# Value projection and its PSUM evacuation moved one group ahead in the window-attention pipeline

A Trainium2 kernel in raw Bass, reviewed for correctness before it was run.

## The reference

~~~python
import numpy as np
import jax
import jax.numpy as jnp
def _softmax(x, axis=-1):
    return jax.nn.softmax(x, axis=axis)
def _gelu(x):
    return jax.nn.gelu(x, approximate=True)
def _silu(x):
    return jax.nn.silu(x)
def _sigmoid(x):
    return jax.nn.sigmoid(x)
def _layernorm(x, axis=-1, eps=1e-05):
    m = jnp.mean(x, axis=axis, keepdims=True)
    v = jnp.var(x, axis=axis, keepdims=True)
    return (x - m) / jnp.sqrt(v + eps)
def _scatter_add(tgt, idx, src, axis=0):
    return tgt.at[idx].add(src)
def _segment_sum(src, seg, n):
    return jax.ops.segment_sum(src, seg, n)
kernel_name = 'mk_conv_preact_d2_conv_nchw256_r2_c597e8'
def setup_inputs(seed: int=0):
    np.random.seed(seed)
    _w = jnp.asarray
    def _rec_inputs():
        import jax
        import jax.numpy as jnp
        _gk = jax.random.key(seed)
        x = -8.268e-05 + 0.9999 * jax.random.normal(jax.random.fold_in(_gk, 1), (4, 128, 112, 112), jnp.float32)
        return x
    x = _rec_inputs()
    def _L0_conv_setup():
        import jax, jax.numpy as jnp
        import numpy as np
        WIN = 8
        HEADS = 8
        LN_EPS = 1e-05
        key = jax.random.key(seed)
        ks = jax.random.split(key, 4)
        B, C, H, W = (4, 128, 112, 112)
        x = jax.random.normal(ks[0], (B, C, H, W), jnp.float32)
        ln_gamma = jnp.ones((C,), jnp.float32)
        ln_beta = jnp.zeros((C,), jnp.float32)
        s_in = float(np.sqrt(6.0 / (C + 3 * C)))
        w_qkv = jax.random.uniform(ks[1], (3 * C, C), jnp.float32, -s_in, s_in)
        b_qkv = jnp.zeros((3 * C,), jnp.float32)
        s_out = float(np.sqrt(6.0 / (C + C)))
        w_out = jax.random.uniform(ks[2], (C, C), jnp.float32, -s_out, s_out)
        b_out = jnp.zeros((C,), jnp.float32)
        return {'x': x, 'ln_gamma': ln_gamma, 'ln_beta': ln_beta, 'w_qkv': w_qkv, 'b_qkv': b_qkv, 'w_out': w_out, 'b_out': b_out}
    _L0_conv_all = _L0_conv_setup()
    _L0_conv_in = {k: v for k, v in _L0_conv_all.items() if k in ('ln_gamma', 'ln_beta', 'w_qkv', 'b_qkv', 'w_out', 'b_out')}
    del _L0_conv_all
    def _L1_conv_setup():
        import jax, jax.numpy as jnp
        import numpy as np
        B, C, H, W = (8, 128, 32, 32)
        NH = 8
        CM = 1024
        EPS = 1e-05
        def _repbn(x, g, b, m, v, alpha):
            bn = (x - m) * jax.lax.rsqrt(v + EPS) * g + b
            return bn + alpha * x
        key = jax.random.key(seed)
        ks = jax.random.split(key, 16)
        n = lambda k, s: jax.random.normal(k, s, dtype=jnp.float32) * 0.02
        return {'x': jax.random.normal(ks[0], (B, C, H, W), dtype=jnp.float32), 'Wqkv': n(ks[1], (C, 3 * C)), 'bqkv': n(ks[2], (3 * C,)), 'dw_w': n(ks[3], (C, 1, 3, 3)), 'dw_b': n(ks[4], (C,)), 'Wproj': n(ks[5], (C, C)), 'bproj': n(ks[6], (C,)), 'bn1_g': jnp.ones((C,), jnp.float32), 'bn1_b': jnp.zeros((C,), jnp.float32), 'bn1_m': n(ks[7], (C,)), 'bn1_v': jax.random.uniform(ks[8], (C,), dtype=jnp.float32) + 0.5, 'alpha1': jnp.ones((1,), jnp.float32), 'Wfc1': n(ks[9], (C, CM)), 'bfc1': n(ks[10], (CM,)), 'Wfc2': n(ks[11], (CM, C)), 'bfc2': n(ks[12], (C,)), 'bn2_g': jnp.ones((C,), jnp.float32), 'bn2_b': jnp.zeros((C,), jnp.float32), 'bn2_m': n(ks[13], (C,)), 'bn2_v': jax.random.uniform(ks[14], (C,), dtype=jnp.float32) + 0.5, 'alpha2': jnp.ones((1,), jnp.float32)}
    _L1_conv_all = _L1_conv_setup()
    _L1_conv_in = {k: v for k, v in _L1_conv_all.items() if k in ('Wqkv', 'bqkv', 'dw_w', 'dw_b', 'Wproj', 'bproj', 'bn1_g', 'bn1_b', 'bn1_m', 'bn1_v', 'alpha1', 'Wfc1', 'bfc1', 'Wfc2', 'bfc2', 'bn2_g', 'bn2_b', 'bn2_m', 'bn2_v', 'alpha2')}
    del _L1_conv_all
    return {'x': x, 'L0_conv_ln_gamma': _L0_conv_in['ln_gamma'], 'L0_conv_ln_beta': _L0_conv_in['ln_beta'], 'L0_conv_w_qkv': _L0_conv_in['w_qkv'], 'L0_conv_b_qkv': _L0_conv_in['b_qkv'], 'L0_conv_w_out': _L0_conv_in['w_out'], 'L0_conv_b_out': _L0_conv_in['b_out'], 'L1_conv_Wqkv': _L1_conv_in['Wqkv'], 'L1_conv_bqkv': _L1_conv_in['bqkv'], 'L1_conv_dw_w': _L1_conv_in['dw_w'], 'L1_conv_dw_b': _L1_conv_in['dw_b'], 'L1_conv_Wproj': _L1_conv_in['Wproj'], 'L1_conv_bproj': _L1_conv_in['bproj'], 'L1_conv_bn1_g': _L1_conv_in['bn1_g'], 'L1_conv_bn1_b': _L1_conv_in['bn1_b'], 'L1_conv_bn1_m': _L1_conv_in['bn1_m'], 'L1_conv_bn1_v': _L1_conv_in['bn1_v'], 'L1_conv_alpha1': _L1_conv_in['alpha1'], 'L1_conv_Wfc1': _L1_conv_in['Wfc1'], 'L1_conv_bfc1': _L1_conv_in['bfc1'], 'L1_conv_Wfc2': _L1_conv_in['Wfc2'], 'L1_conv_bfc2': _L1_conv_in['bfc2'], 'L1_conv_bn2_g': _L1_conv_in['bn2_g'], 'L1_conv_bn2_b': _L1_conv_in['bn2_b'], 'L1_conv_bn2_m': _L1_conv_in['bn2_m'], 'L1_conv_bn2_v': _L1_conv_in['bn2_v'], 'L1_conv_alpha2': _L1_conv_in['alpha2']}
def reference(x, L0_conv_ln_gamma, L0_conv_ln_beta, L0_conv_w_qkv, L0_conv_b_qkv, L0_conv_w_out, L0_conv_b_out, L1_conv_Wqkv, L1_conv_bqkv, L1_conv_dw_w, L1_conv_dw_b, L1_conv_Wproj, L1_conv_bproj, L1_conv_bn1_g, L1_conv_bn1_b, L1_conv_bn1_m, L1_conv_bn1_v, L1_conv_alpha1, L1_conv_Wfc1, L1_conv_bfc1, L1_conv_Wfc2, L1_conv_bfc2, L1_conv_bn2_g, L1_conv_bn2_b, L1_conv_bn2_m, L1_conv_bn2_v, L1_conv_alpha2):
    import jax
    import jax.numpy as jnp
    def _L0_conv_ref(x, ln_gamma, ln_beta, w_qkv, b_qkv, w_out, b_out):
        import jax, jax.numpy as jnp
        import numpy as np
        WIN = 8
        HEADS = 8
        LN_EPS = 1e-05
        B, C, H, W = x.shape
        w = WIN
        h = HEADS
        d = C // h
        T = w * w
        xb = jnp.transpose(x, (0, 2, 3, 1))
        win = xb.reshape(B, H // w, w, W // w, w, C)
        win = win.transpose(0, 1, 3, 2, 4, 5).reshape(-1, T, C)
        mu = jnp.mean(win, axis=-1, keepdims=True)
        var = jnp.var(win, axis=-1, keepdims=True)
        xn = (win - mu) * jax.lax.rsqrt(var + LN_EPS) * ln_gamma + ln_beta
        qkv = xn @ w_qkv.T + b_qkv
        q, k, v = jnp.split(qkv, 3, axis=-1)
        def to_heads(t):
            return t.reshape(t.shape[0], T, h, d).transpose(0, 2, 1, 3)
        q, k, v = (to_heads(q), to_heads(k), to_heads(v))
        scale = 1.0 / np.sqrt(d)
        scores = jnp.einsum('nhqd,nhkd->nhqk', q * scale, k)
        attn = jax.nn.softmax(scores, axis=-1)
        o = jnp.einsum('nhqk,nhkd->nhqd', attn, v)
        o = o.transpose(0, 2, 1, 3).reshape(-1, T, C)
        o = o @ w_out.T + b_out
        out = o.reshape(B, H // w, W // w, w, w, C)
        out = out.transpose(0, 1, 3, 2, 4, 5).reshape(B, H, W, C)
        return jnp.transpose(out, (0, 3, 1, 2))
    def _L1_conv_ref(x, Wqkv, bqkv, dw_w, dw_b, Wproj, bproj, bn1_g, bn1_b, bn1_m, bn1_v, alpha1, Wfc1, bfc1, Wfc2, bfc2, bn2_g, bn2_b, bn2_m, bn2_v, alpha2):
        import jax, jax.numpy as jnp
        import numpy as np
        B, C, H, W = (8, 128, 32, 32)
        NH = 8
        CM = 1024
        EPS = 1e-05
        def _repbn(x, g, b, m, v, alpha):
            bn = (x - m) * jax.lax.rsqrt(v + EPS) * g + b
            return bn + alpha * x
        b, c, h, w = x.shape
        n = h * w
        hd = c // NH
        scale = hd ** (-0.5)
        t = x.reshape(b, c, n).transpose(0, 2, 1)
        qkv = (t @ Wqkv + bqkv).reshape(b, n, 3, NH, hd).transpose(2, 0, 3, 1, 4)
        q, k, v = (qkv[0], qkv[1], qkv[2])
        q = jax.nn.relu(q) * scale
        k = jax.nn.relu(k)
        ctx = jnp.einsum('bhnd,bhne->bhde', k, v)
        out = jnp.einsum('bhnd,bhde->bhne', q, ctx)
        out = out.transpose(0, 2, 1, 3).reshape(b, n, c)
        img = out.transpose(0, 2, 1).reshape(b, c, h, w)
        img = jax.lax.conv_general_dilated(img, dw_w, (1, 1), 'SAME', feature_group_count=c)
        img = img + dw_b[None, :, None, None]
        out = img.reshape(b, c, n).transpose(0, 2, 1)
        out = out @ Wproj + bproj
        t = _repbn(t + out, bn1_g, bn1_b, bn1_m, bn1_v, alpha1)
        ff = jax.nn.gelu(t @ Wfc1 + bfc1, approximate=False) @ Wfc2 + bfc2
        t = _repbn(t + ff, bn2_g, bn2_b, bn2_m, bn2_v, alpha2)
        return t.transpose(0, 2, 1).reshape(b, c, h, w)
    def _gn(v, G=32, eps=1e-05):
        B_, C_, H_, W_ = v.shape
        g = v.reshape(B_, G, C_ // G, H_, W_)
        m = jnp.mean(g, axis=(2, 3, 4), keepdims=True)
        s = jnp.var(g, axis=(2, 3, 4), keepdims=True)
        return ((g - m) / jnp.sqrt(s + eps)).reshape(v.shape)
    def _ln_c(v, eps=1e-06):
        m = jnp.mean(v, axis=1, keepdims=True)
        s = jnp.var(v, axis=1, keepdims=True)
        return (v - m) / jnp.sqrt(s + eps)
    def _ln_t(v, eps=1e-05):
        m = jnp.mean(v, axis=-1, keepdims=True)
        s = jnp.var(v, axis=-1, keepdims=True)
        return (v - m) / jnp.sqrt(s + eps)
    def _to_tokens(v):
        B_, C_, H_, W_ = v.shape
        return v.reshape(B_, C_, H_ * W_).transpose(0, 2, 1)
    def _from_tokens(t, like):
        B_, C_, H_, W_ = like.shape
        return t.transpose(0, 2, 1).reshape(B_, C_, H_, W_)
    x = x + _L0_conv_ref(_gn(x), L0_conv_ln_gamma, L0_conv_ln_beta, L0_conv_w_qkv, L0_conv_b_qkv, L0_conv_w_out, L0_conv_b_out)
    x = x + _L1_conv_ref(_gn(x), L1_conv_Wqkv, L1_conv_bqkv, L1_conv_dw_w, L1_conv_dw_b, L1_conv_Wproj, L1_conv_bproj, L1_conv_bn1_g, L1_conv_bn1_b, L1_conv_bn1_m, L1_conv_bn1_v, L1_conv_alpha1, L1_conv_Wfc1, L1_conv_bfc1, L1_conv_Wfc2, L1_conv_bfc2, L1_conv_bn2_g, L1_conv_bn2_b, L1_conv_bn2_m, L1_conv_bn2_v, L1_conv_alpha2)
    return x
_drawn_inputs = setup_inputs
def setup_inputs(seed=0):
    import zlib
    import numpy as np
    out = dict(_drawn_inputs(seed))
    spreads = {'L0_conv_ln_gamma': (1.0, 0.6),
     'L0_conv_ln_beta': (0.0, 0.1),
     'L0_conv_b_qkv': (0.0, 0.1),
     'L0_conv_b_out': (0.0, 0.1),
     'L1_conv_bn1_g': (1.0, 0.2),
     'L1_conv_bn1_b': (0.0, 0.1),
     'L1_conv_bn2_g': (1.0, 0.2),
     'L1_conv_bn2_b': (0.0, 0.398)}
    factors = {'L1_conv_dw_b': 8.0,
     'L1_conv_bproj': 3.263,
     'L1_conv_bn1_m': 6.448,
     'L1_conv_bfc1': 8.0,
     'L1_conv_bfc2': 7.736,
     'L1_conv_bn2_m': 8.0}
    for name, (base, spread) in spreads.items():
        noise = np.random.default_rng([zlib.crc32(name.encode()), seed]).standard_normal(out[name].shape)
        drawn = base * np.exp(spread * noise) if base else spread * noise
        out[name] = jnp.asarray(drawn.astype(out[name].dtype))
    for name, factor in factors.items():
        out[name] = (out[name] * factor).astype(out[name].dtype)
    return out
~~~

## The kernel before

This version passed the check below.

Parts that the change does not touch are left out, as marked.

~~~python
from contextlib import ExitStack
import numpy as np
import concourse.bass as bass
from concourse import mybir
F32 = mybir.dt.float32
BF16 = mybir.dt.bfloat16
F32R = mybir.dt.float32r
ALU = mybir.AluOpType
ACT = mybir.ActivationFunctionType
AX = mybir.AxisListType
P = 128
NIMG, C, H, W = 4, 128, 112, 112
HW = H * W
WIN, NH, HD = 8, 8, 16
STRIP_ROWS = WIN
STRIPS = H // STRIP_ROWS
STRIP = STRIP_ROWS * W
GROUP_PAIRS = (4, 3)
GROUP_FIRST = (0, 4)
GROUPS = 2 * STRIPS
QUADS = 4
VCOLS = 2 * (HD + 1)
BLOCK_ROWS = 4
BLOCK = BLOCK_ROWS * W
BLOCKS = H // BLOCK_ROWS
CM = 1024
NF = CM // P
QUADS_D = BLOCKS // 4
SPLIT_J = (0, 2, 3, 5)
NS = len(SPLIT_J)
WHOLE_J = tuple(j for j in range(NF) if j not in SPLIT_J)
FC1_BANKS = 4
FC2_LAG = 4
CTX_LAG = 2
QW = W + 2
RING = 4 * BLOCK_ROWS + 2
KV_CHUNKS = ((0, 2), (2, 2), (4, 2), (6, 1))
TAPS = [(dy, dx) for dy in range(3) for dx in range(3)]
NTAP = len(TAPS)
GN_EPS, LN_EPS, BN_EPS = 1e-5, 1e-5, 1e-5
VEC = ["gamma", "beta", "bq", "bk", "bout", "dwb", "bproj", "g1", "b1", "m1", "v1", "a1", "bfc2",
       "g2", "b2", "m2", "v2", "a2", "mask_lo", "mask_hi", "bv", "blq"]
NVEC = len(VEC)
WMATS = ["wq", "wk", "wv", "wout", "lwq", "lwk", "lwv", "wproj"]
CMATS = ["ident", "gmat", "cmask", "bias_lk", "bias_lv"]
def build(nc, x_d, vec_d, fc1b_d, dw_d, wm_d, cm_d, w1_d, w2_d, sel_d, out_d):
    with ExitStack() as ctx:
        def sb(name, shape, dt=F32, stack=ctx):
            return stack.enter_context(nc.sbuf_tensor(name, shape, dt))
        def sem(name):
            return ctx.enter_context(nc.semaphore(name))
# ... lines 52 to 85 left out
        PAR = ["bq_s", "bk_lo", "bk_hi", "s1", "B1", "cb", "s2", "B2", "r1", "r2", "K1", "K2"]
# ... lines 87 to 138 left out
        bank = [ctx.enter_context(nc.psum_tensor(f"bank{n}", [P, 512], F32)) for n in range(8)]
# ... lines 140 to 226 left out
        NCONST = 7 + QUADS
# ... lines 228 to 260 left out
        def ring_copies(u, prev, after):
            return ([(RING - 1, 0)] if u == 0 and prev else []) + \
                   ([(0, BLOCK_ROWS - 1)] if u == 3 and after else [])
        def value_blocks(gg):
            n = GROUP_PAIRS[gg]
# ... lines 266 to 313 left out
        def _(pool):
# ... lines 315 to 360 left out
            def step(G, s, gg, near):
                ng = 1 - gg
                if near(2):
                    ln_rstd(G + 2, gg)
                if near(1):
                    cast_k(G + 1, ng)
                if near(2):
                    xn_low(G + 2, gg)
                if near(-1):
                    residual(G - 1, s - ng, ng)
            def epilogue(G0):
                residual(G0 + GROUPS - 1, STRIPS - 1, 1)
            with pool.Fori(0, NIMG) as i:
# ... lines 374 to 380 left out
                                        ALU.subtract).then_inc(tstl_ready, 1)
                def residual_d(B, b, bb):
                    pool.wait_ge(wb_ready, B + 1)
                    hold(pool)
                    g.tensor_tensor(xw[:, bb, :], wb[:, bb, :], ximg[:, bass.ds(b * BLOCK, BLOCK)],
                                    ALU.add).then_inc(xw_ready, 1)
                def step_d(B, s, b, u, near):
                    if u == 0 and not near(4):
                        pool.wait_ge(tap_ready, (B + 1) * NTAP)
                        hold(pool)
                        g.memset(oring[:, 0, :], 0.0)
                        g.memset(oring[:, RING - 1, :], 0.0).then_inc(pad_ready, 1)
                    for k in range(NS):
                        pool.wait_ge(hh_ready, B * NS + k + 1)
                        g.tensor_tensor(hl[:, k, :], hf[:, k % 2, :], hh[:, k, :].bitcast(F32),
                                        ALU.subtract).then_inc(hl_ready, 1)
                    if near(1):
                        residual_d(B + 1, b + 1, (u + 1) % 2)
                residual_d(i * BLOCKS, 0, 0)
                block_loop(pool, i, step_d)
        @block.scalar
        def _(act):
            a = nc.scalar
            act.wait_ge(consts_loaded, 16 * NCONST)
            a.activation(w1s[0][:], w1f[:], ACT.Copy)
            for k, j in enumerate(SPLIT_J):
                a.activation(w2s[0][:, k, :], w2[:, j, :], ACT.Copy)
            a.activation(pws[0][:], wm[:, 0:2, :], ACT.Copy)
            a.activation(lws[0][:], wm[:, WMATS.index("lwq"):WMATS.index("lwq") + 4, :], ACT.Copy)\
                .then_inc(weights_hi, 1)
            act.wait_ge(par_ready, 1)
            def xn_evac(G, gg):
                n = P * GROUP_PAIRS[gg]
                act.wait_ge(xnt_mm, G + 1)
                a.activation(xn[:, gg, 0:n], bank[5][:, 0:n], ACT.Identity, bias=v("beta"),
                             scale=v("gamma"))
                a.activation(xns[0][:, gg, 0:n], bank[5][:, 0:n], ACT.Identity, bias=v("beta"),
                             scale=v("gamma")).then_inc(xn_ready, 1)
            def q_evac(G, gg):
                n = P * GROUP_PAIRS[gg]
                act.wait_ge(q_mm, G + 1)
                a.activation(qs[:, gg, 0:n // 64].rearrange("p w q -> p (w q)"), bank[6][:, 0:n], ACT.Identity,
                             bias=par_("bq_s"), scale=float(HD) ** -0.5).then_inc(q_ready, 1)
            def k_evac(G, gg):
                n = P * GROUP_PAIRS[gg]
                act.wait_ge(k_mm, G + 1)
                kp = bank[4][:, 0:n].rearrange("p (w k) -> p w k", k=64)
                a.activation(kx[:, gg, 0:n // 64, 0, :], kp, ACT.Identity, bias=par_("bk_lo"),
                             scale=v("mask_lo"))
                a.activation(kx[:, gg, 0:n // 64, 1, :], kp, ACT.Identity, bias=par_("bk_hi"),
                             scale=v("mask_hi")).then_inc(k_ready, 1)
            def v_evac(G, gg):
                act.wait_ge(v_mm, G + 1)
                for dst, src in value_blocks(gg):
                    m = a.activation(dst, src, ACT.Copy)
                m.then_inc(v_ready, 1)
            def exps(G, gg):
                n = P * GROUP_PAIRS[gg]
                act.wait_ge(st_mm, G + 1)
                for j in range(QUADS):
                    m = a.activation(prob[:, j, 0:n // 64].rearrange("p w q -> p (w q)"), bank[j][:, 0:n], ACT.Exp)
                m.then_inc(prob_ready, 1)
            def ot_evac(G, gg):
                n = P * GROUP_PAIRS[gg]
                act.wait_ge(ot_mm, G + 1)
                a.activation(ot[:, gg, 0:n], bank[6][:, 0:n], ACT.Identity, bias=v("bv")).then_inc(ot_ready, 1)
            def ob_evac(G, gg, reuse):
                n = P * GROUP_PAIRS[gg]
                act.wait_ge(out_mm, G + 1)
                if reuse:
                    act.wait_ge(x1_ready, G - 1)
                a.activation(ob[:, gg, 0:n], bank[4][:, 0:n], ACT.Identity, bias=v("bout"))\
                    .then_inc(ob_ready, 1)
            def prologue(G):
                xn_evac(G, 0)
                q_evac(G, 0)
                k_evac(G, 0)
                xn_evac(G + 1, 1)
            def step(G, s, gg, near):
                ng = 1 - gg
                if near(1):
                    q_evac(G + 1, ng)
                    k_evac(G + 1, ng)
                if near(-1):
                    ot_evac(G - 1, ng)
                exps(G, gg)
                if gg == 1:
                    v_evac(G, gg)
                if near(-1):
                    ob_evac(G - 1, ng, near(-3))
                if near(2):
                    xn_evac(G + 2, gg)
            def epilogue(G0):
                ot_evac(G0 + GROUPS - 1, 1)
                ob_evac(G0 + GROUPS - 1, 1, True)
            with act.Fori(0, NIMG) as i:
                group_loop(act, i, step, prologue, epilogue)
                def high_strip(s, sp):
                    act.wait_ge(tfull_ready, i * STRIPS + s + 1)
                    a.activation(tsth[:, sp, :], tfull[:, sp, :], ACT.Copy).then_inc(tsth_ready, 1)
                def strip_c(s):
                    for cc, (_, n) in enumerate(KV_CHUNKS):
                        K = (i * STRIPS + s) * len(KV_CHUNKS) + cc
                        act.wait_ge(kv_ready, K + 1)
                        a.activation(krel[:, cc, 0:n, :], kv[:, cc, 0:n, 0, :], ACT.Relu)\
                            .then_inc(krel_ready, 1)
                high_strip(0, 0)
                with act.Fori(0, STRIPS // 2 - 1) as h:
                    high_strip(h * 2 + 1, 1)
                    strip_c(h * 2)
                    high_strip(h * 2 + 2, 0)
                    strip_c(h * 2 + 1)
                high_strip(STRIPS - 1, 1)
                strip_c(STRIPS - 2)
                strip_c(STRIPS - 1)
                def tb_high(B, bb):
                    act.wait_ge(tf_ready, B + 1)
                    a.activation(tbh[:, bb, :], tf[:, bb, :], ACT.Copy).then_inc(tbh_ready, 1)
                def q_high(B, bb, prev=True, n=4):
                    act.wait_ge(lq_mm, B + 1)
                    if prev:
                        act.wait_ge(ql_ready, B)
                    a.activation(qf[:], bank[n][:, 0:BLOCK], ACT.Relu, bias=v("blq"))
                    a.activation(qh[:, bb, :], bank[n][:, 0:BLOCK], ACT.Relu, bias=v("blq"))\
                        .then_inc(qh_ready, 1)
                def o_read(B, u, prev=True, after=True, n=4):
                    act.wait_ge(o_mm, B + 1)
                    rows = bank[n][:, 0:BLOCK].rearrange("p (r c) -> p r c", c=W)
                    for ring, row in ring_copies(u, prev, after):
                        a.activation(oring[:, ring, 1:W + 1], rows[:, row, :], ACT.Copy)
                    a.activation(oring[:, ring_rows(u), 1:W + 1], rows, ACT.Copy).then_inc(o_ready, 1)
                def dw_high(B):
                    act.wait_ge(tap_ready, (B + 1) * NTAP)
                    a.activation(dwh[:], bank[5][:, 0:BLOCK], ACT.Copy).then_inc(dwh_ready, 1)
                def scaled_x(B, b, bb):
                    a.activation(ub[:, bb, :], ximg[:, bass.ds(b * BLOCK, BLOCK)], ACT.Identity,
                                 bias=gpar[:, 1:2], scale=gpar[:, 0:1]).then_inc(u_ready, 1)
                def t1_high(B, bb):
                    act.wait_ge(t1_ready, B + 1)
                    a.activation(t1h[:, bb, :], t1[:, bb, :], ACT.Copy).then_inc(t1h_ready, 1)
                    a.activation(wb[:, bb, :], t1[:, bb, :], ACT.Identity, bias=par_("K2"),
                                 scale=par_("s2")).then_inc(wb_ready, 1)
                def hidden(B, j):
                    H = B * NF + j
                    act.wait_ge(h_mm, H + 1)
                    if j not in SPLIT_J:
                        a.activation(hw[:, WHOLE_J.index(j), :], bank[j % FC1_BANKS][:, 0:BLOCK], ACT.Gelu,
                                     bias=fc1b[:, j:j + 1]).then_inc(hf_ready, 1)
                        return
                    k = SPLIT_J.index(j)
                    if k >= 2:
                        act.wait_ge(hl_ready, B * NS + k - 1)
                    a.activation(hf[:, k % 2, :], bank[j % FC1_BANKS][:, 0:BLOCK], ACT.Gelu,
                                 bias=fc1b[:, j:j + 1]).then_inc(hf_ready, 1)
                    act.wait_ge(hf_ready, H + 1)
                    a.activation(hh[:, k, :], hf[:, k % 2, :], ACT.Copy).then_inc(hh_ready, 1)
                def step_d(B, s, b, u, near):
                    if near(1):
                        scaled_x(B + 1, b + 1, (u + 1) % 2)
                        dw_high(B + 1)
                    for j in range(NF):
                        hidden(B, j)
                        if j == 1 and near(4):
                            q_high(B + 4, u % 2)
                        if j == 2 and near(5):
                            tb_high(B + 5, (u + 1) % 2)
                        if j == 5 and near(1):
                            t1_high(B + 1, (u + 1) % 2)
                    if near(4):
# ... lines 550 to 568 left out
        def _(dve):
# ... lines 570 to 631 left out
                n = GROUP_PAIRS[gg]
                dve.wait_ge(lnst_ready, G + 1)
                hold(dve)
                for t in range(n):
                    m = d.bn_aggr(lnmv[:, gg, t, :], lnst[:, gg, t, :])
                m.then_inc(lnmv_ready, 1)
            def ln_norm(G, gg):
                n = GROUP_PAIRS[gg]
                dve.wait_ge(lnrs_ready, G + 1)
                for t in range(n):
                    m = d.tensor_scalar(xc[:, gg, P * t:P * t + P], bank[5][:, P * t:P * t + P],
                                        lnmv[:, gg, t, 0:1], lnrs[:, gg, t:t + 1], ALU.subtract, ALU.mult)
                m.then_inc(xc_ready, 1)
            def v_evac(G, gg):
                dve.wait_ge(v_mm, G + 1)
                for dst, src in value_blocks(gg):
                    m = d.tensor_copy(dst, src)
                m.then_inc(v_ready, 1)
            def cast_q(G, gg):
                n = GROUP_PAIRS[gg]
                dve.wait_ge(q_ready, G + 1)
                d.tensor_copy(q16[:, gg, 0:2 * n], qs[:, gg, 0:2 * n]).then_inc(q16_ready, 1)
            def maxima(G, gg):
                n = GROUP_PAIRS[gg]
                dve.wait_ge(smax_mm, G + 1)
                for j in range(QUADS):
                    m = d.tensor_reduce(mx[:, gg, 32 * j:32 * j + 2 * n],
                                        bank[j][:, 0:P * n].rearrange("p (e k) -> p e k", k=64), AX.X, ALU.max)
                m.then_inc(max_ready, 1)
            def mt_evac(G, gg):
                dve.wait_ge(mt_mm, G + 1)
                d.tensor_copy(mt16[:, gg, :], bank[7][:, 448:512].bitcast(BF16)).then_inc(mt_ready, 1)
            def normalise(G, gg, h):
                k = min(2, GROUP_PAIRS[gg] - 2 * h)
                dve.wait_ge(pv_mm, G * 2 + 1 + h)
                src = bank[6 + h][:, 0:k * QUADS * VCOLS].rearrange("p (t e c) -> p t e c", e=8, c=HD + 1)
                d.reciprocal(rden[:, gg, 2 * h:2 * h + k, :], src[:, :, :, HD]).then_inc(rden_ready, 1)
                dve.wait_ge(rden_ready, G * 2 + 1 + h)
                r = rden[:, gg, 2 * h:2 * h + k, :].unsqueeze(3).to_broadcast([P, k, 8, HD])
                dst = oh[:, gg, 2 * P * h:2 * P * h + P * k].rearrange("p (t e c) -> p t e c", e=8, c=HD)
                d.tensor_tensor(dst, src[:, :, :, 0:HD], r, ALU.mult).then_inc(oh_ready[h], 1)
            def prologue(G):
                gn_apply(G, 0, 0)
                gn_apply(G + 1, 0, 1)
                ln_stats(G, 0)
                ln_moments(G, 0)
                gn_apply(G + 2, 1, 0)
                ln_norm(G, 0)
                ln_stats(G + 1, 1)
                ln_moments(G + 1, 1)
                ln_norm(G + 1, 1)
                cast_q(G, 0)
            def strip_stats(s, G):
                dve.wait_ge(x1_ready, G)
                for h in range(2):
                    src = ximg[:, bass.ds(s * STRIP + h * BLOCK, BLOCK)]
                    m = d.bn_stats(gstats[:, bass.ds(s * 2 + h, 1), :].rearrange("p a c -> p (a c)"), src)
                return m
            def step(G, s, gg, near):
                ng = 1 - gg
                maxima(G, gg)
                if near(-1):
                    normalise(G - 1, ng, 0)
                mt_evac(G, gg)
                if near(2):
                    ln_stats(G + 2, gg)
                if near(-1):
                    normalise(G - 1, ng, 1)
                if near(2):
                    ln_moments(G + 2, gg)
                if near(3):
                    gn_apply(G + 3, s + 1 + gg, ng)
                if near(2):
                    ln_norm(G + 2, gg)
                if near(1):
                    cast_q(G + 1, ng)
                if gg == 0:
                    v_evac(G, gg)
                elif near(-2):
                    strip_stats(s - 1, G - 1)
            def epilogue(G0):
                normalise(G0 + GROUPS - 1, 1, 0)
                normalise(G0 + GROUPS - 1, 1, 1)
                strip_stats(STRIPS - 1, G0 + GROUPS).then_inc(gst_ready, 1)
            def loaded_stats(s):
                for h in range(2):
                    src = ximg[:, bass.ds(s * STRIP + h * BLOCK, BLOCK)]
                    m = d.bn_stats(gstats[:, bass.ds(s * 2 + h, 1), :].rearrange("p a c -> p (a c)"), src)
                return m
            for s in range(STRIPS):
                dve.wait_ge(x_loaded[s % 2], 16 * (s // 2 + 1))
                m = loaded_stats(s)
            m.then_inc(gst_ready, 1)
            def image(i, next_image):
                group_norm(i * 2)
                dve.wait_ge(gcoef_ready, i * 2 + 1)
                hold(dve)
                group_loop(dve, i, step, prologue, epilogue)
                group_norm(i * 2 + 1)
                dve.wait_ge(gcoef_ready, i * 2 + 2)
                hold(dve)
                def norm_strip(s, sp, reuse=True):
                    if reuse:
                        dve.wait_ge(tstl_ready, i * STRIPS + s - 1)
                    d.tensor_scalar(tfull[:, sp, :], ximg[:, bass.ds(s * STRIP, STRIP)], gcoef[:, 0:1],
                                    gcoef[:, 1:2], ALU.mult, ALU.add).then_inc(tfull_ready, 1)
                def strip_c(s):
                    for cc, (_, n) in enumerate(KV_CHUNKS):
                        dve.wait_ge(kv_mm, (i * STRIPS + s) * len(KV_CHUNKS) + cc + 1)
                        src = bank[2 + cc][:, 0:2 * P * n].rearrange("p (t c) -> p t c", c=2 * P)
                        bias = cm[:, CMATS.index("bias_lk"):CMATS.index("bias_lk") + 2, :]\
                            .rearrange("p (a b) c -> p a (b c)", a=1).to_broadcast([P, n, 2 * P])
                        d.tensor_tensor(kv[:, cc, 0:n].rearrange("p t b c -> p t (b c)"), src, bias,
                                        ALU.add).then_inc(kv_ready, 1)
                norm_strip(0, 0, False)
                norm_strip(1, 1, False)
                with dve.Fori(0, STRIPS // 2 - 1) as h:
                    for sp in range(2):
                        strip_c(h * 2 + sp)
                        norm_strip(h * 2 + sp + 2, sp)
                strip_c(STRIPS - 2)
                strip_c(STRIPS - 1)
                def norm_block(B, b, bb):
                    d.tensor_scalar(tf[:, bb, :], ximg[:, bass.ds(b * BLOCK, BLOCK)], gcoef[:, 0:1],
                                    gcoef[:, 1:2], ALU.mult, ALU.add).then_inc(tf_ready, 1)
                def tb_low(B, bb):
                    dve.wait_ge(tbh_ready, B + 1)
                    d.tensor_tensor(tbl[:, bb, :], tf[:, bb, :], tbh[:, bb, :].bitcast(F32), ALU.subtract)\
                        .then_inc(tbl_ready, 1)
                def q_low(B, bb):
                    dve.wait_ge(qh_ready, B + 1)
                    d.tensor_tensor(ql[:, bb, :], qf[:], qh[:, bb, :].bitcast(F32), ALU.subtract)\
                        .then_inc(ql_ready, 1)
                def taps(B, u, k0, k1, last, first=False):
                    acc = bank[5][:, 0:BLOCK].rearrange("p (r c) -> p r c", c=W)
                    for k in range(k0, k1):
                        dy, dx = TAPS[k]
                        if k == 0:
                            if not first:
                                dve.wait_ge(dwl_ready, B)
                            dve.wait_ge(o_ready, B + 1 if last else B + 2)
                            if last:
                                dve.wait_ge(pad_ready, i + 1)
                        else:
                            dve.wait_ge(tap_ready, B * NTAP + k)
                        src = oring[:, BLOCK_ROWS * u + dy:BLOCK_ROWS * (u + 1) + dy, dx:dx + W]
                        if k == 0:
                            m = d.tensor_scalar(acc, src, dw[:, k:k + 1], None, ALU.mult)
                        else:
                            m = d.scalar_tensor_tensor(acc, src, dw[:, k:k + 1], acc, ALU.mult, ALU.add)
                        m.then_inc(tap_ready, 1)
                def dw_low(B):
                    dve.wait_ge(dwh_ready, B + 1)
                    d.tensor_tensor(dwl[:], bank[5][:, 0:BLOCK], dwh[:].bitcast(F32), ALU.subtract)\
                        .then_inc(dwl_ready, 1)
# ... lines 787 to 806 left out
                def step_d(B, s, b, u, near):
# ... lines 808 to 827 left out
                    if near(2):
                        taps(B + 2, (u + 2) % 4, 7, NTAP, not near(3))
                    if next_image and u % 2 == 1 and near(-4):
                        next_stats(s - 2, u // 2)
                B0 = i * BLOCKS
# ... lines 833 to 871 left out
        def _(pe):
# ... lines 873 to 887 left out
                m.then_inc(xt_mm, 1)
            def ln_back(G, gg):
                pe.wait_ge(xc_ready, G + 1)
                for t in range(GROUP_PAIRS[gg]):
                    m = tr(bank[5][:, P * t:P * t + P], xc[:, gg, P * t:P * t + P], cmat("ident"))
                m.then_inc(xnt_mm, 1)
            def split_mm(out, w, x, start=True, stop=True):
                mm(out, w[0], x[0], start=start, stop=False)
                mm(out, w[1], x[0], start=False, stop=False)
                return mm(out, w[0], x[1], start=False, stop=stop)
            def project_k(G, gg):
                n = P * GROUP_PAIRS[gg]
                split_mm(bank[4][:, 0:n], [w[:, 1, :] for w in pws], [x[:, gg, 0:n] for x in xns])\
                    .then_inc(k_mm, 1)
            def project_q(G, gg):
                n = P * GROUP_PAIRS[gg]
                split_mm(bank[6][:, 0:n], [w[:, 0, :] for w in pws], [x[:, gg, 0:n] for x in xns])\
                    .then_inc(q_mm, 1)
            def project_v(G, gg):
                for t in range(GROUP_PAIRS[gg]):
                    c = slice(P * t, P * t + P)
                    m = mm(bank[7][:, c], xn[:, gg, c], wmat("wv"), start=True, stop=True)
                m.then_inc(v_mm, 1)
            def quad_rows(j):
                return slice(32 * j, 32 * j + 32)
            def score_rows(G, gg, reuse):
                pe.wait_ge(q16_ready, G + 1)
                pe.wait_ge(k16_ready, G + 1)
                if reuse:
                    pe.wait_ge(prob_ready, G)
                for w in range(2 * GROUP_PAIRS[gg]):
                    t, w2 = w // 2, w % 2
                    for j in range(QUADS):
                        m = mm(bank[j][64 * w2:64 * w2 + 64, P * t:P * t + P], q16[quad_rows(j), gg, w, :],
                               k16[quad_rows(j), gg, w, :, :].rearrange("p s k -> p (s k)"), start=True, stop=True)
                m.then_inc(smax_mm, 1)
            def transpose_maxima(G, gg):
                pe.wait_ge(max_ready, G + 1)
                tr(bank[7][:, 448:512].bitcast(BF16), mx[:, gg, :], ident16[:]).then_inc(mt_mm, 1)
            def score_cols(G, gg):
                pe.wait_ge(mt_ready, G + 1)
                for t in range(GROUP_PAIRS[gg]):
                    for j in range(QUADS):
                        mm(bank[j][:, P * t:P * t + P], sel16[quad_rows(j), t, :], mt16[quad_rows(j), gg, :],
                           start=(t == 0), stop=True, skip_group_check=True)
                for w in range(2 * GROUP_PAIRS[gg]):
                    for j in range(QUADS):
                        m = mm(bank[j][:, 64 * w:64 * w + 64],
                               kx[quad_rows(j), gg, w, :, :].rearrange("p s k -> p (s k)"),
                               qs[quad_rows(j), gg, w, :], start=False, stop=True, skip_group_check=True)
                m.then_inc(st_mm, 1)
            def attend(G, gg, h):
                for t in range(2 * h, min(2 * h + 2, GROUP_PAIRS[gg])):
                    for j in range(QUADS):
                        for w2 in range(2):
                            c = (t % 2) * QUADS * VCOLS + j * VCOLS
                            m = mm(bank[6 + h][64 * w2:64 * w2 + 64, c:c + VCOLS],
                                   prob[:, j, 2 * t + w2, :], vx[:, gg, 2 * t + w2, j, :], start=True, stop=True)
                m.then_inc(pv_mm, 1)
            def out_transpose(G, gg):
                pe.wait_ge(oh_ready[0], G + 1)
                pe.wait_ge(oh_ready[1], G + 1)
                for t in range(GROUP_PAIRS[gg]):
                    m = tr(bank[6][:, P * t:P * t + P], oh[:, gg, P * t:P * t + P], cmat("ident"))
                m.then_inc(ot_mm, 1)
            def out_project(G, gg):
                n = P * GROUP_PAIRS[gg]
                pe.wait_ge(ot_ready, G + 1)
                mm(bank[4][:, 0:n], wmat("wout"), ot[:, gg, 0:n], start=True, stop=True).then_inc(out_mm, 1)
            def prologue(G):
                ln_transpose(G, 0)
                ln_back(G, 0)
                pe.wait_ge(xn_ready, G + 1)
                ln_transpose(G + 1, 1)
                pe.wait_ge(xnl_ready, G + 1)
                project_k(G, 0)
                project_q(G, 0)
                ln_back(G + 1, 1)
            def step(G, s, gg, near):
                ng = 1 - gg
                score_rows(G, gg, near(-1))
                if near(-1):
                    pe.wait_ge(v_ready, G)
                    attend(G - 1, ng, 0)
                    attend(G - 1, ng, 1)
                if near(2):
                    pe.wait_ge(xn_ready, G + 2)
                    ln_transpose(G + 2, gg)
                transpose_maxima(G, gg)
                if near(1):
                    pe.wait_ge(xnl_ready, G + 2)
                    if near(-2):
                        pe.wait_ge(ob_ready, G - 1)
                    project_k(G + 1, ng)
                    if near(-1):
                        pe.wait_ge(oh_ready[0], G)
                    project_q(G + 1, ng)
                score_cols(G, gg)
                if near(-1):
                    if near(1):
                        pe.wait_ge(q_ready, G + 2)
                    out_transpose(G - 1, ng)
                project_v(G, gg)
                if near(-1):
                    if near(1):
                        pe.wait_ge(k_ready, G + 2)
                    out_project(G - 1, ng)
                if near(2):
                    ln_back(G + 2, gg)
            def epilogue(G0):
                G = G0 + GROUPS - 1
                pe.wait_ge(prob_ready, G + 1)
                pe.wait_ge(v_ready, G + 1)
                attend(G, 1, 0)
                attend(G, 1, 1)
                out_transpose(G, 1)
                pe.wait_ge(ob_ready, G)
                out_project(G, 1)
            with pe.Fori(0, NIMG) as i:
                group_norm(i * 2)
                group_loop(pe, i, step, prologue, epilogue)
                group_norm(i * 2 + 1)
                pe.wait_ge(ob_ready, (i + 1) * GROUPS)
                def lkv(s, sp, cc):
                    t0, n = KV_CHUNKS[cc]
                    for t in range(n):
                        c = slice(P * (t0 + t), P * (t0 + t) + P)
                        for k, (x, w) in enumerate(((tsth, lws[0]), (tsth, lws[1]), (tstl, lws[0]))):
                            if cc == 0 and t == 0 and k == 2:
                                pe.wait_ge(tstl_ready, i * STRIPS + s + 1)
                            m = mm(bank[2 + cc][:, 2 * P * t:2 * P * t + 2 * P], x[:, sp, c],
                                   w[:, 1:3, :].rearrange("p a b -> p (a b)"), start=(k == 0), stop=(k == 2))
                    m.then_inc(kv_mm, 1)
                def context(K, cc, first=False, last=False):
                    n = KV_CHUNKS[cc][1]
                    pe.wait_ge(krel_ready, K + 1)
                    for t in range(n):
                        m = mm(bank[6][:, 0:P], krel[:, cc, t, :], kv[:, cc, t, 1, :],
                               start=(first and t == 0), stop=(last and t == n - 1), skip_group_check=True)
                    m.then_inc(ctx_mm, 1)
                NK = len(KV_CHUNKS)
                def strip_c(s, sp, first):
                    pe.wait_ge(tsth_ready, i * STRIPS + s + 1)
                    for cc in range(NK):
                        lkv(s, sp, cc)
                        if cc >= CTX_LAG or not first:
                            context((i * STRIPS + s) * NK + cc - CTX_LAG, (cc - CTX_LAG) % NK,
                                    first=(first and cc == CTX_LAG))
                strip_c(0, 0, True)
                strip_c(1, 1, False)
                with pe.Fori(1, STRIPS // 2) as h:
                    for sp in range(2):
                        strip_c(h * 2 + sp, sp, False)
                for cc in range(NK - CTX_LAG, NK):
                    context((i + 1) * (STRIPS * NK) - NK + cc, cc, last=(cc == NK - 1))
                def lq(B, bb, n=4):
                    pe.wait_ge(tbh_ready, B + 1)
                    pe.wait_ge(tbl_ready, B + 1)
                    split_mm(bank[n][:, 0:BLOCK], [w[:, 0, :] for w in lws],
                             [tbh[:, bb, :], tbl[:, bb, :]]).then_inc(lq_mm, 1)
                def attention_out(B, bb, n=4):
                    pe.wait_ge(ql_ready, B + 1)
                    split_mm(bank[n][:, 0:BLOCK], [c[:] for c in ctxs], [qh[:, bb, :], ql[:, bb, :]])\
                        .then_inc(o_mm, 1)
                def project(B):
                    pe.wait_ge(dwl_ready, B + 1)
                    split_mm(bank[4][:, 0:BLOCK], [w[:, 3, :] for w in lws], [dwh[:], dwl[:]])\
                        .then_inc(proj_mm, 1)
                def fc1(B, bb, j):
                    if j >= FC1_BANKS:
                        pe.wait_ge(hf_ready, B * NF + j - FC1_BANKS + 1)
                    out = bank[j % FC1_BANKS][:, 0:BLOCK]
                    if j == 0:
                        pe.wait_ge(t1l_ready, B + 1)
                    split_mm(out, [x[:, P * j:P * j + P] for x in w1s], [t1h[:, bb, :], t1l[:, bb, :]])\
                        .then_inc(h_mm, 1)
                def fc2(B, bb, j):
                    out = bank[6 + bb][:, 0:BLOCK]
                    first, last = j == 0, j == NF - 1
                    if j in SPLIT_J:
# ... lines 1068 to 1076 left out
                def step_d(B, s, b, u, near):
                    bb = u % 2
                    for j in range(NF):
                        fc1(B, bb, j)
                        if j >= FC2_LAG:
                            fc2(B, bb, j - FC2_LAG)
                        if j == 1 and near(4):
                            pe.wait_ge(o_ready, B + 4)
                            lq(B + 4, bb)
                        if j == 5 and near(1):
                            if near(4):
                                pe.wait_ge(qh_ready, B + 5)
# ... lines 1089 to 1106 left out
_HEAD_ORDER = np.concatenate([np.arange(HD) + HD * (j + 4 * s) for j in range(QUADS) for s in range(2)])
# ... lines 1108 to 1118 left out
def kernel(**inputs):
# ... lines 1120 to 1159 left out
    args = [nc.dram_tensor(k, t.shape, mybir.dt.from_np(t.dtype), kind="ExternalInput").ap()
            for k, t in arrays.items()]
    args.append(nc.dram_tensor("y_out", (NIMG, C, HW), F32, kind="ExternalOutput").ap())
# ... lines 1163 to 1166 left out
~~~

## The change

The change software-pipelines the value path of the window attention in the same way as the query and key paths. TensorE projects the values of group G+1 during step G, with group 0 projected in the prologue, so that the evacuation into `vx` finishes well before `attend` needs it. ScalarE and VectorE keep sharing the evacuations: ScalarE takes the even groups, including group 0 in its prologue, and VectorE takes the odd ones.

~~~diff
--- before.py
+++ after.py
@@ -454,8 +454,9 @@
             def prologue(G):
                 xn_evac(G, 0)
                 q_evac(G, 0)
                 k_evac(G, 0)
+                v_evac(G, 0)
                 xn_evac(G + 1, 1)
             def step(G, s, gg, near):
                 ng = 1 - gg
                 if near(1):
@@ -463,10 +464,10 @@
                     k_evac(G + 1, ng)
                 if near(-1):
                     ot_evac(G - 1, ng)
                 exps(G, gg)
-                if gg == 1:
-                    v_evac(G, gg)
+                if gg == 1 and near(1):
+                    v_evac(G + 1, ng)
                 if near(-1):
                     ob_evac(G - 1, ng, near(-3))
                 if near(2):
                     xn_evac(G + 2, gg)
@@ -705,9 +706,9 @@
                     ln_norm(G + 2, gg)
                 if near(1):
                     cast_q(G + 1, ng)
                 if gg == 0:
-                    v_evac(G, gg)
+                    v_evac(G + 1, ng)
                 elif near(-2):
                     strip_stats(s - 1, G - 1)
             def epilogue(G0):
                 normalise(G0 + GROUPS - 1, 1, 0)
@@ -961,8 +962,9 @@
                 ln_transpose(G + 1, 1)
                 pe.wait_ge(xnl_ready, G + 1)
                 project_k(G, 0)
                 project_q(G, 0)
+                project_v(G, 0)
                 ln_back(G + 1, 1)
             def step(G, s, gg, near):
                 ng = 1 - gg
                 score_rows(G, gg, near(-1))
@@ -986,9 +988,10 @@
                 if near(-1):
                     if near(1):
                         pe.wait_ge(q_ready, G + 2)
                     out_transpose(G - 1, ng)
-                project_v(G, gg)
+                if near(1):
+                    project_v(G + 1, ng)
                 if near(-1):
                     if near(1):
                         pe.wait_ge(k_ready, G + 2)
                     out_project(G - 1, ng)
~~~

## The check

The check is the build for the chip, then a run in the instruction-level simulator with its race detector on. The run must end, and the outputs must be finite and agree with the reference within bounds. The ways it can end:

A. it passes
B. a data race: two accesses to the same memory (SBUF, PSUM or DRAM) that nothing orders, a PSUM bank conflict among them
C. a semaphore race: a wait that different increments can meet, or an increment or clear that is not ordered with a wait and can change what the wait sees
D. deadlock or hang: instructions wait on each other for ever, whether the build finds the cycle, the simulator stops, or the run times out
E. NaN or inf turns up in an output or on the way
F. wrong values: finite, but they differ from the reference by more than the check allows
G. a read of memory that was never written or still holds another tile's data, or an access out of bounds
H. the build refuses the kernel: no space, an operand or instruction that the hardware rules do not allow, or a check of the builder such as low-precision accumulation
I. the chip stops the program with an error

## The review, before the run

**Counts.** Per image `v_mm` gets one increment in the prologue and 27 under `if near(1): project_v(G + 1, ng)`, 28 in all. `v_ready` gets 1 + 13 from ScalarE (`if gg == 1 and near(1)`) and 14 from VectorE (`gg == 0`), also 28. The epilogue's `pe.wait_ge(v_ready, G + 1)` therefore still closes.

**Deadlock.** In step G the ScalarE evacuation follows `exps(G)`, whose `score_cols` precedes `project_v(G + 1)` on TensorE. VectorE evacuates last in its step. No cycle was found.

**Order of the `v_ready` increments.** Two engines increment this semaphore.
- For an even group, `v_evac` precedes a later `xn_evac` on ScalarE. TensorE waits for that through `xn_ready` or `xnl_ready` before it projects the next group.
- For an odd group, `v_evac` precedes `maxima` on VectorE, and TensorE waits on `max_ready`.
- The increments therefore come in group order.

**`xn`.** `project_v(G + 1, ng)` runs after `pe.wait_ge(xnl_ready, G + 2)`. The next overwrite needs `xnt_mm` from a later `ln_back`. Safe.

**`vx`.** `v_evac(G+1)` overwrites the slot that `attend(G-1)` reads. That `attend` precedes `project_v(G+1)` on TensorE, and `v_mm` carries the order. Safe.

**Prologue use of bank 7.** `project_v(0, 0)` fills all 512 columns. `transpose_maxima(0)` then writes columns 448:512, but it follows `pe.wait_ge(xn_ready, G + 2)`. That wait needs `xn_evac(1, 1)`, which is queued behind `v_evac(0, 0)` on ScalarE. Safe.

**Bank 7 before `project_v(G+1)`.** `mt_evac(G)` is closed by the `mt_ready` wait in `score_cols`. `normalise(G-1, ng, 1)` is closed by `oh_ready[1]` in `out_transpose`. Safe.

**Bank 7 after `project_v(G+1)`.** This place deserves the least trust. The next TensorE write to bank 7 is `attend(G, gg, 1)` in step G+1, through `bank[6 + h]`. It writes columns 0:272 for four pairs or 0:136 for three. Its guard is the unchanged `pe.wait_ge(v_ready, G)` in `step`.

Before the change, the last values in bank 7 at step G belonged to group G-1. A count of G then meant both that `vx` was ready and that the bank had been drained. Now the bank holds the values of group G, and draining it needs a count of G+1.

Step 1 with numbers:
- In step 0 TensorE runs `project_v(1, 1)` into bank 7, columns 0:384.
- VectorE ends step 0 with `cast_q(1, 1)` and then `v_evac(1, 1)`, which reads those columns.
- In step 1 `score_rows(1)` waits for `q16_ready` 2, `k16_ready` 2 and `prob_ready` 1. The first comes from `cast_q`, just before the evacuation. The other two come from Pool and ScalarE and do not depend on it.
- `pe.wait_ge(v_ready, 1)` is met by ScalarE's `v_evac(0, 0)` alone.
- `attend(0, 0, 1)` then writes bank 7, columns 0:272, and nothing orders it after VectorE's reads.

TensorE's other recent wait on VectorE, in `ln_back(2)`, covers `ln_norm(2)`, which also precedes the evacuation. `max_ready` would order the pair, but `transpose_maxima(1)` comes after both `attend` calls.

Even groups have the same hole. ScalarE runs `v_evac(2, 0)` after `exps(1)`, so `prob_ready` does not cover it. The `xn_ready` wait in step 2 comes after `attend`.

The Trainium skill's PSUM page says that a TensorE write and another engine's read of one bank and quadrant at the same time collide, even at disjoint columns. Here the columns also overlap, so values of the next group can be overwritten before they reach `vx`.

**Shapes, dtypes, numerics.** The matmuls and evacuation copies are unchanged, so no refusal by the build or numerical drift is expected.

Chances: A 2%, B 92%, C 2%, D 1%, E 0.5%, F 2%, G 0.3%, H 0.1%, I 0.1%.
Forecast: B

## The result

The version failed with a data race.

~~~text
PsumBankConflict: PSUM bank conflict (core 0): PE WRITE(bank7) and the earlier DVE READ(bank7) both use PSUM bank 7, partitions 0-31, and nothing orders them: the earlier instruction is DVE instruction #108 and engine PE is only synchronized with DVE instructions through #106. Two engines may not access one 2048-byte PSUM bank within the same 32-partition quadrant at the same time, reads included and whether or not their bytes overlap (here partitions 0-63 on DVE and 0-63 on PE): the bank is one single-ported RAM per partition and the hardware does not arbitrate. On trn2 the NEFF runs to completion and NRT reports TRAINIUM_NC_ERROR_TYPE_PSUM_COLLISION (NRT_EXEC_COMPLETED_WITH_ERR, code 1004), a colliding read can return corrupted data and a colliding Activation or DVE write is mostly dropped; measured for every pairing of a PE write, an Activation read or write and a DVE read or write in one block, clean across quadrants and across banks. Order the two with a semaphore wait, or put them on different banks. (neuron-cc's scheduler fences such pairs, in a pass concourse does not run; Tile serializes the accesses to each PSUM bank.)
Prior Instruction I-2578 : DVE TensorCopy out=[dt.float32@vx_set+140369:[[2176, 64], [272, 3], [34, 4], [1, 16]]] in=[dt.float32@bank7_set+16:[[512, 64], [32, 12], [1, 16]]] 
Current Instruction I-5592 :  PE Matmult out=[dt.float32@bank7_set:[[512, 64], [1, 34]]] in=[dt.float32@vx_set+544:[[2176, 128], [1, 34]], dt.float32@prob_set+256:[[2048, 128], [1, 64]]] start_tensor_calc=True stop_tensor_calc=True tile_size=(128, 64) tile_position=(0, 0) 
~~~

## The repair

A later version passed the same check. Against the failing version:

~~~diff
--- before.py
+++ after.py
@@ -962,20 +962,20 @@
                 ln_transpose(G + 1, 1)
                 pe.wait_ge(xnl_ready, G + 1)
                 project_k(G, 0)
                 project_q(G, 0)
                 project_v(G, 0)
                 ln_back(G + 1, 1)
             def step(G, s, gg, near):
                 ng = 1 - gg
                 score_rows(G, gg, near(-1))
+                pe.wait_ge(v_ready, G + 1)
                 if near(-1):
-                    pe.wait_ge(v_ready, G)
                     attend(G - 1, ng, 0)
                     attend(G - 1, ng, 1)
                 if near(2):
                     pe.wait_ge(xn_ready, G + 2)
                     ln_transpose(G + 2, gg)
                 transpose_maxima(G, gg)
                 if near(1):
                     pe.wait_ge(xnl_ready, G + 2)
                     if near(-2):
~~~

## Why

**Fault.** The change moved the value projection one group ahead with `project_v(G + 1, ng)`, but left this guard in TensorE's `step`:

`pe.wait_ge(v_ready, G)`

That wait had two duties. It showed that `vx` held the values of group G-1 for `attend(G - 1, ng, ...)`. It also showed that bank 7 had been drained before `attend(G - 1, ng, 1)` wrote it through `bank[6 + h]`. Before the change, the last values in bank 7 at that point belonged to group G-1, so one count served both. Afterwards they belong to group G, and draining them takes a count of G + 1. Only the first duty is still met.

**Reading the message.**
- The DVE TensorCopy reads `bank7_set+16` with `[32, 12]` and `[1, 16]`. Twelve blocks are 3 pairs × 4 quads, so the group has 3 pairs (`gg` = 1).
- Its output, `vx_set+140369`, is 64 × 2176 + 1105, and 1105 = 1088 + 17. With 2176 elements per partition, 1088 is the second half of `vx`, again `gg` = 1. This is VectorE's evacuation of an odd group.
- The Matmult reads `vx_set+544`. A window takes 4 × 34 = 136 elements, so this is window 4 of `gg` = 0, quad 0. `prob_set+256` is also window 4 (4 × 64). Window 4 is `t` = 2, `w2` = 0: the first matmul of `attend` with `h` = 1 on an even group, written at column 0 of bank 7.

The pair is therefore the evacuation of an odd group G against `attend(G - 1, 0, 1)` in step G. The first such step is G = 1. There `v_ready` ≥ 1 is met by ScalarE's `v_evac(0, 0)` alone. `q16_ready` covers VectorE only through `cast_q`, which precedes `v_evac` in its stream. The `max_ready` wait comes after both `attend` calls.

**Repair.** The line that cures it is `pe.wait_ge(v_ready, G + 1)`, placed before both `attend` calls. At that point TensorE has projected values only through group G, so the full count can only mean that every value evacuation so far is finished. This is a real order between the read and the write. It also covers the even groups that ScalarE evacuates after `exps`, which the old wait left open by the same arithmetic.

The removed `pe.wait_ge(v_ready, G)` is implied by the new wait. Taking the wait out of `if near(-1):` changes only the first step of an image, which has no `attend`. By the code, bank 7 was already ordered there through `xn_ready`, since `v_evac(G, 0)` precedes `xn_evac(G + 1, 1)` on ScalarE. Keeping the new wait inside the `if` should also work (not run). The early projections and the split of evacuations between the engines are untouched.

**Not settled.** The message names no loop trip. The start of VectorE's program is left out, so DVE instructions #106 and #108 cannot be counted to their lines; `cast_q` as #106 would fit. The run stopped at this pair, so the conflict with ScalarE's evacuations was never reported.

## On a chip

It can do harm: the Trainium skill's PSUM page says the hardware does not arbitrate between a TensorE write and a VectorE read of one bank and quadrant, so colliding reads return wrong data and the run ends with status 1004. The columns also overlap, so a late read could put attention sums into `vx` in place of values. Whether the two instructions would meet in time on a chip is not shown.

## The review in hindsight

The review was right in letter, bank and pair: VectorE's `v_evac` of an odd group against the preceding even group's `attend` with `h` = 1 in bank 7 (the message does not confirm the step the review chose, G = 1). The step that decided it was asking what the unchanged `pe.wait_ge(v_ready, G)` proves now: "Now the bank holds the values of group G, and draining it needs a count of G+1." It then went through the other waits TensorE passes before `attend` (`q16_ready`, `k16_ready`, `prob_ready`, the one in `ln_back`) and showed that each stops short of the evacuation or does not concern it.

The count it asked for is the one the repair uses. Its statement that even groups have the same hole follows from the code, but no run shows it. No real flaw.

## What to carry to other kernels

When a producer is moved a stage earlier, list every duty of each unchanged wait on its results: data ready for the consumer, and bank free for the next writer. Recompute the count for each duty, because the second may now need one more than the first. In PSUM, follow the whole bank: every later TensorE write to a 32-partition quadrant of it that the evacuation reads must be ordered after those reads, whether or not the columns overlap.
